# A change to a kernel

A Trainium2 kernel in raw Bass. Each change is traced through the code before it is run; then its result is given, and at the end why.

## The inputs

From the reference program:

~~~python
kernel_name = 'mk_flamingo_gated_d2_seqx_r8_f2ac7b'
~~~

The reference program's inputs, by name, type and shape:

~~~text
x: float32 [64, 128, 128]
ctx_1024: float32 [64, 77, 128]
g_xattn: float32 [2]
g_ffn: float32 [2]
L0_xattn_fm_w: float32 [8, 8]
L0_xattn_fm_b: float32 [8]
L0_xattn_fc_w: float32 [128, 256]
L0_xattn_fc_b: float32 [128]
L0_ffn_router_w: float32 [8, 128]
L0_ffn_actor_w1: float32 [50, 128]
L0_ffn_actor_b1: float32 [50]
L0_ffn_actor_w2: float32 [6, 50]
L0_ffn_actor_b2: float32 [6]
L0_ffn_gate_w: float32 [8, 336, 128]
L0_ffn_up_w: float32 [8, 336, 128]
L0_ffn_down_w: float32 [8, 128, 336]
L1_xattn_Wq: float32 [128, 128]
L1_xattn_bq: float32 [128]
L1_xattn_Wk: float32 [128, 128]
L1_xattn_bk: float32 [128]
L1_xattn_Wv: float32 [128, 128]
L1_xattn_bv: float32 [128]
L1_xattn_Wo: float32 [128, 128]
L1_xattn_bo: float32 [128]
L1_xattn_rel_key_table: float32 [257, 8]
L1_xattn_rel_value_table: float32 [257, 8]
L1_ffn_Wg: float32 [128, 8]
L1_ffn_W1: float32 [8, 128, 256]
L1_ffn_W2: float32 [8, 256, 128]
~~~

## The kernel

This version passes the check below. Parts that the changes do not touch are left out, as marked.

~~~python
from contextlib import ExitStack
from functools import partial
import concourse.bass as bass
from concourse import mybir
F32 = mybir.dt.float32
F16 = mybir.dt.float16
BF16 = mybir.dt.bfloat16
ALU = mybir.AluOpType
ACT = mybir.ActivationFunctionType
AX_X = mybir.AxisListType.X
P = 128
D = 128
KC = 77
NH = 16
HD = D // NH
VSCALE = 1 / 8
FD = 2 * HD
HQ = 4
QW = HQ * KC
EPS = 1e-5
# ... lines 21 to 26 stand in the diff
NE = 8
GB = 4
GT = GB * P
AH = 50
MAX_K = 6
# ... lines 32 to 34 left out
FULL = NE * (I0 // P)
# ... lines 36 to 42 left out
RING = 8
def wait(eng, sem, value):
    if isinstance(value, int) and value <= 0:
        return
    eng.wait_ge(sem, value)
def inside(n, lo, hi):
    return lo <= n < hi if isinstance(n, int) else True
# ... lines 50 to 60 left out
def layernorm_constants(nc, name, stats, mean, rstd, B, shift=None):
    with ExitStack() as ctx:
        def sb(n, w):
            return ctx.enter_context(nc.sbuf_tensor(f"{name}_{n}", [P, w], F32))
# ... lines 65 to 67 left out
        with nc.Block(name=name) as block:
# ... lines 69 to 73 left out
            def _(dve):
# ... lines 75 to 80 left out
                half = [stats[:, :, k] for k in range(6)]
# ... lines 82 to 99 left out
def load_x(nc, B, x, x_all, stats, routers):
    G = 4
    with ExitStack() as ctx:
        loaded = [ctx.enter_context(nc.semaphore(f"x_loaded{g}")) for g in range(G)]
        cleared, filled = (ctx.enter_context(nc.semaphore(n)) for n in ("routers_cleared", "routers_filled"))
        with nc.Block(name="load") as block:
# ... lines 106 to 120 left out
            def _(dve):
                gelu = routers[0]
                nc.vector.memset(gelu.tanh_scale[:, :], GELU_CUBE * (2.0 / 3.141592653589793) ** 0.5).then_inc(filled, 1)
                nc.vector.memset(gelu.half[:, :], 0.5).then_inc(filled, 1)
# ... lines 125 to 132 left out
def feature_attention(nc, B, io, x_all, stats, mean, rstd, xn_shift, ident, gates, ctx_t, weights):
    with ExitStack() as ctx:
        own_semaphores = []
        def sb(n, s, d=F32):
            return ctx.enter_context(nc.sbuf_tensor("a0_" + n, s, d))
        def parts(n, s):
            return [sb(f"{n}_{k}", s, F16) for k in ("high", "low")]
        def ps(n):
            return ctx.enter_context(nc.psum_tensor("a0_" + n, [P, 512], F32))
        def sem(n):
            own_semaphores.append(nc.alloc_semaphore("a0_" + n))
            return own_semaphores[-1]
# ... lines 145 to 169 left out
        mix_ps = [ps(f"mix{p}") for p in range(2)]
        prep_ps, fin_ps = ps("prep"), ps("fin")
# ... lines 172 to 177 left out
        prob_ready, prob_high, prob_low = sem("prob_ready"), sem("prob_high"), sem("prob_low")
        prob_3_whole, prob_3_low = sem("prob_3_whole"), sem("prob_3_low")
        mixed_by_quarter, rden_ready, mixed_ready = sem("mixed_by_quarter"), sem("rden_ready"), sem("mixed_ready")
        mixed_turned, mixed_copied = sem("mixed_turned"), sem("mixed_copied")
        y_ready, x_biased, x_ready = sem("y_ready"), sem("x_biased"), sem("x_ready")
# ... lines 183 to 186 left out
        with nc.Block(name="a0") as block:
# ... lines 188 to 202 left out
            def _(pe):
                def prep_turn(n, p):
                    if inside(n, 0, B):
# ... lines 206 to 208 left out
                        nc.tensor.transpose(prep_ps[:, 0:P], xn[p][:, :], ident[:, :]).then_inc(xn_t, 1)
                def prep_z(n, p):
                    if inside(n, 0, B):
# ... lines 212 to 215 left out
                        for c in range(2):
                            mm = nc.tensor.matmul(prep_ps[:, 256 * c:256 * c + P + KC], fm_w[:, c, :], xc[p][:, :],
                                                  start=True, stop=True)
                        mm.then_inc(z_ready, 1)
                def prep_value(n, p):
                    if inside(n, 0, B):
                        pe.wait_ge(feat_ready, min(n + 2, B) if isinstance(n, int) else n + 2)
                        for c in range(2):
                            mm = nc.tensor.transpose(prep_ps[0:KC, P * c:P * (c + 1)], feat[p][:, c, P:P + KC],
                                                     ident[:, :])
                        mm.then_inc(value_t, 1)
# ... lines 227 to 234 left out
                def turn(n, u):
                    if inside(n, 0, B):
# ... lines 237 to 240 left out
                        else:
                            wait(pe, prob_low, 3 * n + max(u - 1, 0))
                        for h in range(HQ):
                            mm = nc.tensor.transpose(trans_ps[u % 2][0:KC, P * h:P * (h + 1)], prob[u][:, h, :],
                                                     ident[:, :])
                        mm.then_inc(prob_ready, 1)
                def mix(n, p, u):
                    if inside(n, 0, B):
                        if u == 3:
                            pe.wait_ge(prob_3_low, n + 1)
                        else:
                            pe.wait_ge(prob_low, 3 * n + u + 1)
                        if u == 0:
                            pe.wait_ge(value_low, n + 1)
                            wait(pe, mixed_ready, n - 1)
                        for h in range(HQ):
                            head = 4 * u + h
                            for k, (a, b) in enumerate(((0, 0), (0, 1), (1, 0))):
                                mm = nc.tensor.matmul(mix_ps[p][:, head * (FD + 1):(head + 1) * (FD + 1)],
                                                      prob_t[u][a][:, h, :], vfeat[p][b][:, head, :],
                                                      start=(k == 0), stop=(k == 2))
                        mm.then_inc(mixed_by_quarter, 1)
                def fin_turn(n, p):
                    if inside(n, 0, B):
                        pe.wait_ge(mixed_ready, n + 1)
                        wait(pe, x_ready, n)
                        flat = mixed[p][:, :, :].rearrange("q h f -> q (h f)")
                        for c in range(2):
                            mm = nc.tensor.transpose(fin_ps[:, P * c:P * (c + 1)], flat[:, P * c:P * (c + 1)],
                                                     ident[:, :])
                        mm.then_inc(mixed_turned, 1)
                def fin_project(n, p):
                    if inside(n, 0, B):
                        pe.wait_ge(mixed_copied, n + 1)
                        for c in range(2):
                            mm = nc.tensor.matmul(fin_ps[:, 0:D], mixed_t[p][:, c, :], fc_w[:, c, :],
                                                  start=(c == 0), stop=(c == 1))
                        mm.then_inc(y_ready, 1)
# ... lines 279 to 297 left out
            def _(act):
                def copy_xn(n, p):
                    if inside(n, 0, B):
                        act.wait_ge(xn_t, n + 1)
                        wait(act, z_ready, n - 1)
                        nc.scalar.activation(xc[p][:, 0:P], prep_ps[:, 0:P], ACT.Copy).then_inc(xn_copied, 1)
# ... lines 304 to 308 left out
                def high_value(n, p):
                    if inside(n, 0, B):
# ... lines 311 to 313 left out
                        nc.scalar.activation(vfeat[p][0][:, :, 0:FD], v, ACT.Copy, scale=VSCALE).then_inc(value_high, 1)
# ... lines 315 to 318 left out
                def high_prob(n, u):
                    if inside(n, 0, B):
                        act.wait_ge(prob_ready, 4 * n + u + 1)
                        wait(act, mixed_by_quarter, 4 * n + u - 3)
                        nc.scalar.activation(prob_t[u][0][:, :, :],
                                             trans_ps[u % 2][0:KC, :].rearrange("k (h q) -> k h q", h=HQ),
                                             ACT.Copy).then_inc(prob_high, 1)
# ... lines 326 to 414 left out
            def _(dve):
# ... lines 416 to 427 left out
                def row_max(n, u):
                    if inside(n, 0, B):
                        s = score_ps[u % 2][:, 0:QW].rearrange("q (h k) -> q h k", h=HQ)
                        dve.wait_ge(score_ready, 4 * n + u + 1)
                        nc.vector.tensor_reduce(top[u][:, :], s, AX_X, ALU.max).then_inc(top_ready, 1)
                def subtract_max(n, u):
                    if inside(n, 0, B):
                        s = score_ps[u % 2][:, 0:QW].rearrange("q (h k) -> q h k", h=HQ)
                        dve.wait_ge(top_ready, 4 * n + u + 1)
                        wait(dve, prob_ready, 4 * n + u - 3)
                        nc.vector.tensor_tensor(prob[u][:, :, :], s, top[u][:, :].unsqueeze(2).broadcast_to([P, HQ, KC]),
                                                ALU.subtract).then_inc(shifted, 1)
# ... lines 440 to 457 left out
                def divide(n, p):
                    if inside(n, 0, B):
                        m = mix_ps[p][:, 0:NH * (FD + 1)].rearrange("q (h f) -> q h f", h=NH)
                        dve.wait_ge(rden_ready, n + 1)
                        wait(dve, mixed_turned, n - 1)
                        nc.vector.tensor_tensor(mixed[p][:, :, :], m[:, :, 0:FD],
                                                rden[p][:, :].unsqueeze(2).broadcast_to([P, NH, FD]),
                                                ALU.mult).then_inc(mixed_ready, 1)
                def residual(n):
                    if inside(n, 0, B):
                        dve.wait_ge(y_ready, n + 1)
                        dve.wait_ge(x_biased, n + 1)
                        nc.vector.tensor_tensor(x_all[:, n, :], x_all[:, n, :], fin_ps[:, 0:D],
                                                ALU.add).then_inc(x_ready, 1)
                def statistics(n):
                    if inside(n, 0, B):
                        dve.wait_ge(x_ready, n + 1)
                        nc.vector.bn_stats(stats[:, n, :], x_all[:, n, :])
# ... lines 476 to 510 left out
    half = t[:, FULL:FULL + NE // 2, :]
# ... lines 512 to 514 left out
        own = s[2 * P - 2 * R0:2 * P - 2 * R0 + HALF, :, 2, :].rearrange("r (e h) d -> r e h d", h=2)[:, :, h, :]
# ... lines 516 to 521 left out
        def sb(n, s):
            return ctx.enter_context(nc.sbuf_tensor(f"{name}_{n}", s, F32))
        rows = P // stack
# ... lines 525 to 531 left out
        self.bias, self.tanh_scale, self.half = sb("bias", [P, 1]), sb("tanh_scale", [P, 1]), sb("half", [P, 1])
# ... lines 533 to 537 left out
        for own, to in pieces:
# ... lines 539 to 545 left out
def stacked_router(nc, name, B, io, x_all, mean, rstd, ident, x_high, x_low, logits, stack, tables, weights, actor=None):
    G, ROWS = B // GB, P // stack
    S, TURN, XT, XN = G // stack, 4, 2 * stack, 4
    OUT = MAX_K + NE if actor else P
    with ExitStack() as ctx:
        def sb(n, s):
            return ctx.enter_context(nc.sbuf_tensor(f"{name}_{n}", s, F32))
        def ps(n, k):
            return [ctx.enter_context(nc.psum_tensor(f"{name}_{n}{p}", [P, GT], F32)) for p in range(k)]
        def sem(n):
            return ctx.enter_context(nc.semaphore(f"{name}_{n}"))
# ... lines 557 to 559 left out
        rows = [sb(f"rows{p}", [P, GT]) for p in range(2)]
        turn_ps, rows_ps, out_ps = ps("turn_ps", TURN), ps("rows_ps", 2), ps("out_ps", 2)
# ... lines 562 to 580 left out
        with nc.Block(name=name) as block:
# ... lines 582 to 663 left out
            def _(pe):
# ... lines 665 to 681 left out
                def by_token(s):
                    if inside(s, 0, S):
                        pe.wait_ge(rows_ready, s + 1)
                        wait(pe, out_copied, s - 1)
                        for t in range(GB):
                            own = rows[s % 2][:, P * t:P * (t + 1)]
                            if actor:
                                mm = nc.tensor.matmul(out_ps[s % 2][:, stack * OUT * t:stack * OUT * (t + 1)], own,
                                                      w_out[:, :], start=True, stop=True)
                            else:
                                mm = nc.tensor.transpose(out_ps[s % 2][:, OUT * t:OUT * (t + 1)], own, ident[:, :])
# ... lines 693 to 703 left out
            def _(act):
# ... lines 705 to 722 left out
                def copy_rows(s):
                    if not actor and inside(s, 0, S):
                        act.wait_ge(rows_ps_ready, s + 1)
                        wait(act, out_ready, s - 1)
                        nc.scalar.activation(rows[s % 2][:, :], rows_ps[s % 2][:, :], ACT.Copy).then_inc(rows_ready, 1)
# ... lines 728 to 745 left out
def expert_scores(nc, name, B, io, logits, actor, scores, gate, ident=None, s_dram=None, loads=(), loads_in=None):
    with ExitStack() as ctx:
        def sb(n, s):
            return ctx.enter_context(nc.sbuf_tensor(f"{name}_{n}", s, F32))
        probs, rank, cmp_ = sb("probs", [P, B, NE]), sb("rank", [P, B, NE]), sb("cmp", [P, B, NE])
        one, total = sb("one", [P, B]), sb("total", [P, B])
        after = sb("after", [P, NE])
        first, allowed, best = sb("first", [P, MAX_K]), sb("allowed", [P, B]), sb("best", [P, B])
        if s_dram is not None:
            by_expert, turned = sb("by_expert", [P, NE, B]), sb("turned", [P, NE * B])
            turn_ps = ctx.enter_context(nc.psum_tensor(f"{name}_turn_ps", [P, NE * B], F32))
# ... lines 757 to 763 left out
        with nc.Block(name=name) as block:
            @block.sync
            def _(sp):
# ... lines 767 to 771 left out
                if s_dram is not None:
                    sp.wait_ge(turn_copied, 1)
                    rows = s_dram.rearrange("e (n t) -> (e n) t", t=P).rearrange("(c r) t -> r c t", r=P)
# ... lines 775 to 783 left out
            if s_dram is not None:
                @block.tensor
                def _(pe):
                    pe.wait_ge(scores_ready, 1)
                    flat = by_expert[:, :, :].rearrange("q e n -> q (e n)")
                    for c in range(NE * B // P):
                        mm = nc.tensor.transpose(turn_ps[:, P * c:P * (c + 1)], flat[:, P * c:P * (c + 1)], ident[:, :])
# ... lines 791 to 836 left out
def scored_experts(nc, name, B, x_high, x_low, x_all, s_dram, w_in, w_down, stats, tables, staged, staged_in):
    G, M, RING, LAG, BANKS = B // GB, M0, 7, 4, 3
    with ExitStack() as ctx:
        def sb(n, s, d=F32, k=RING):
            return [ctx.enter_context(nc.sbuf_tensor(f"{name}_{n}{j}", s, d)) for j in range(k)]
        def ps(n, k):
            return [ctx.enter_context(nc.psum_tensor(f"{name}_{n}{p}", [P, GT], F32)) for p in range(k)]
        def sem(n):
            return ctx.enter_context(nc.semaphore(f"{name}_{n}"))
# ... lines 846 to 852 left out
        x_ready = sem("x_ready")
# ... lines 854 to 873 left out
        with nc.Block(name=name) as block:
# ... lines 875 to 886 left out
            def _(pe):
# ... lines 888 to 896 left out
                def down(g, p, m):
                    pe.wait_ge(low_ready, M * g + m + 1)
                    if m == 0:
                        wait(pe, x_ready, g - 1)
                    r = m % RING
                    for t in range(GB):
                        own, dst = slice(P * t, P * (t + 1)), y_ps[p][:, D * t:D * (t + 1)]
                        for k, (h, part) in enumerate(((high, 0), (high, 1), (low, 0))):
                            mm = nc.tensor.matmul(dst, h[r][:, own], w_down[part][:, m, :],
                                                  start=(m == 0 and t == 0 and k == 0), stop=(m == M - 1 and k == 2),
                                                  skip_group_check=True)
                    mm.then_inc(down_done, 1)
# ... lines 909 to 916 left out
            def _(act):
                def split(g, p, m):
# ... lines 919 to 921 left out
                    nc.scalar.activation(high[r][:, :], hidden[r][:, :], ACT.Copy).then_inc(high_ready, 1)
# ... lines 923 to 930 left out
                for t32, (t_high, _) in zip(staged, tables):
                    nc.scalar.activation(t_high[:, :, :], t32[:, :, :], ACT.Copy).then_inc(tables_high, 1)
# ... lines 933 to 936 left out
            def _(dve):
# ... lines 938 to 945 left out
                def accumulate(g, p):
                    dve.wait_ge(down_done, M * (g + 1))
                    nc.vector.scalar_tensor_tensor(out=by_group[:, g, :], in0=y_ps[p][:, :], scalar=1.0 / WSCALE,
                                                   in1=by_group[:, g, :], op0=ALU.mult, op1=ALU.add).then_inc(x_ready, 1)
                def statistics(g, p):
                    dve.wait_ge(x_ready, g + 1)
                    for t in range(GB):
                        nc.vector.bn_stats(stats[:, GB * g + t, :], x_all[:, GB * g + t, :])
# ... lines 954 to 985 left out
def experts(nc, name, B, x_high, x_low, x_all, scores, w_in, w_down, rows, per, lag, banks, out=None, stats=None):
    G, M = B // GB, NE * per
    with ExitStack() as ctx:
        def sb(n, s, d=F32):
            return [ctx.enter_context(nc.sbuf_tensor(f"{name}_{n}{k}", s, d)) for k in range(RING)]
        def ps(n, k):
            return [ctx.enter_context(nc.psum_tensor(f"{name}_{n}{p}", [P, GT], F32)) for p in range(k)]
        def sem(n):
            return ctx.enter_context(nc.semaphore(f"{name}_{n}"))
# ... lines 995 to 1000 left out
        x_ready = sem("x_ready")
# ... lines 1002 to 1013 left out
        with nc.Block(name=name) as block:
            @block.tensor
            def _(pe):
                def project(g, m):
                    for k, (wh, wl) in enumerate(w_in):
# ... lines 1019 to 1023 left out
                        mm = nc.tensor.matmul(dst, wh[:, 0, own], x_low[:, g, :], start=False, stop=True)
                    mm.then_inc(in_ready, 1)
                def down(g, m):
                    e, c = m // per, m % per
                    pe.wait_ge(low_ready, M * g + m + 1)
                    if c == 0:
                        wait(pe, x_ready, NE * g + e - 1)
                    for t in range(GB):
                        own, dst = slice(P * t, P * (t + 1)), y_ps[e % 2][:, D * t:D * (t + 1)]
                        parts = [(high, 0), (high, 1), (low, 0)]
                        for k, (h, part) in enumerate(parts):
                            mm = nc.tensor.matmul(dst, h[m % RING][:, own], w_down[part][:, m, :],
                                                  start=(c == 0 and t == 0 and k == 0), stop=(c == per - 1 and k == 2),
                                                  skip_group_check=True)
                    mm.then_inc(down_done, 1)
# ... lines 1039 to 1046 left out
            def _(act):
                def split(g, m):
                    act.wait_ge(hidden_ready, M * g + m + 1)
                    wait(act, down_done, M * g + m + 1 - RING)
                    nc.scalar.activation(high[m % RING][:, :], hidden[m % RING][:, :], ACT.Copy).then_inc(high_ready, 1)
# ... lines 1052 to 1062 left out
            def _(dve):
                def accumulate(g, e):
                    dve.wait_ge(down_done, M * g + per * (e + 1))
                    for t in range(GB):
                        n = GB * g + t
                        wait(dve, x_ready, NE * g + e)
# ... lines 1069 to 1071 left out
                    last.then_inc(x_ready, 1)
                    if e == NE - 1 and stats is not None:
                        dve.wait_ge(x_ready, NE * (g + 1))
# ... lines 1075 to 1103 left out
            if out is not None:
                @block.sync
                def _(sp):
                    def group(g):
                        sp.wait_ge(x_ready, NE * (g + 1))
# ... lines 1109 to 1112 left out
def relative_attention(nc, B, io, x_all, stats, mean, rstd, xn_shift, ident, gates, ctx_t, tables, q_dram, r_dram):
    with ExitStack() as ctx:
        def sb(n, s, d=F32):
            return ctx.enter_context(nc.sbuf_tensor("a1_" + n, s, d))
        def parts(n, s):
            return [sb(f"{n}_{k}", s, F16) for k in ("high", "low")]
        def ps(n):
            return ctx.enter_context(nc.psum_tensor("a1_" + n, [P, 512], F32))
        def sem(n):
            return ctx.enter_context(nc.semaphore("a1_" + n))
        w_q, w_rows, w_k, w_v, key_table, value_table = tables
        w_o, w_out = sb("w_o", [P, D]), parts("w_out", [P, D])
        b_q, b_k, b_v, b_o = sb("b_q", [P, 1]), sb("b_k", [P, 1]), sb("b_v", [P, P]), sb("b_o", [P, D])
        b_rows, head_mask, high_rows = sb("b_rows", [P, D]), sb("head_mask", [P, NH]), sb("high_rows", [P, 1])
        xn = [sb(f"xn{p}", [P, D]) for p in range(2)]
# ... lines 1128 to 1139 stand in the diff
        mixed_t = [parts(f"mixed_t{p}", [P, P]) for p in range(2)]
        top = [sb(f"top{k}", [P, 4]) for k in range(4)]
        sel, bias_rows = sb("sel", [P, P], F16), sb("bias_rows", [P, D], F16)
# ... lines 1143 to 1149 stand in the diff
        q_read = [t.rearrange("(g r) -> g r", r=Q_PITCH)[:, 0:QC * QC * QB * NH]
                  .rearrange("g (b w) -> b g w", w=QC * NH) for t in q_dram]
        r_written = [t.rearrange("(g c) (h d) -> c h g d", c=QC, d=HD) for t in r_dram]
        weights_in, weights_ready, bias_ready = sem("weights_in"), sem("weights_ready"), sem("bias_ready")
# ... lines 1154 to 1156 left out
        xn_ready, xn_t = sem("xn_ready"), sem("xn_t")
        xt_high, xt_low = sem("xt_high"), sem("xt_low")
        proj_ready, proj_high, proj_low = sem("proj_ready"), sem("proj_high"), sem("proj_low")
        rows_low, q_head_ready, bias_split = sem("rows_low"), sem("q_head"), sem("bias_split")
# ... lines 1161 to 1167 stand in the diff
        SCALE = float(HD) ** -0.5
        FIRST, LO, HI, LAST = -4, 4, B - 4, B + 4
        WEIGHTS = [(w_o, "w_o"), (b_q, "b_q"), (b_k, "b_k"), (b_v, "b_v"), (b_o, "b_o"), (b_rows, "b_rows"),
                   (head_mask, "head_mask16"), (high_rows, "high_rows")]
        def products(a, b):
            return [(a[0], b[0]), (a[0], b[1]), (a[1], b[0])]
        with nc.Block(name="a1") as block:
            @block.sync
            def _(sp):
# ... lines 1177 to 1182 left out
                def write_queries(n, p):
                    if inside(n, 0, B):
                        sp.wait_ge(rows_low, n + 1)
                        sp.dma_start(q_written[p], q_parts[p][:, :, :].rearrange("q a (d h) -> q (a d) h", d=HD)
                                     ).then_inc(q_out[p], 16)
                def write_relative(n, p):
                    if inside(n, 0, B):
                        sp.wait_ge(rel_copied, 4 * n + 4)
                        for c in range(QC):
                            sp.dma_start(r_written[p][c], rel_all[p][NH * c:NH * (c + 1), :, HD * c:HD * (c + 1)]
                                         ).then_inc(r_out[p], 16)
                def read_relative(n, p):
                    if inside(n, 0, B):
                        sp.wait_ge(r_out[p], (n - p) * QC * 8 + QC * 16)
                        sp.dma_start(rel[p][:, :, :].rearrange("q h d -> q (h d)"), r_dram[p]).then_inc(r_in[p], 16)
# ... lines 1198 to 1203 left out
            def _(pe):
                def prep_turn(n, p):
                    if inside(n, 0, B):
                        pe.wait_ge(xn_ready, n + 1)
                        wait(pe, proj_low, n)
                        nc.tensor.transpose(prep_ps[:, 0:P], xn[p][:, :], ident[:, :]).then_inc(xn_t, 1)
                def product(dst, a, b):
                    for k, (lhs, rhs) in enumerate(products(a, b)):
                        mm = nc.tensor.matmul(dst, lhs, rhs, start=(k == 0), stop=(k == 2))
                    return mm
                def project(n, p):
                    if inside(n, -2, B):
                        wait(pe, proj_low, n + 2)
# ... lines 1217 to 1229 left out
                def scores(n, p, u):
                    if inside(n, 0, B):
                        if u == 0:
                            pe.wait_ge(q_head_ready, 2 * n + 2)
                            pe.wait_ge(proj_low, n + 2)
                            pe.wait_ge(q_in[p], (n - p) * 8 + 16)
                        wait(pe, shifted, 4 * n + u - 1)
                        for j in range(4):
# ... lines 1238 to 1241 left out
                            for k in range(2):
                                mm = nc.tensor.matmul(dst, q_pos[p][:, g, :], key_table[k][:, 0, window],
                                                      start=False, stop=(k == 1))
                        mm.then_inc(score_ready, 1)
                def turn(n, u):
                    if inside(n, 0, B):
                        pe.wait_ge(exped, 4 * n + u + 1)
                        wait(pe, prob_low, 4 * n + u - 1)
                        for j in range(4):
                            mm = nc.tensor.transpose(trans_ps[u % 2][0:KC, P * j:P * (j + 1)], prob[u][:, j, :],
                                                     ident[:, :])
                        mm.then_inc(prob_ready, 1)
                def relative(n, p, u):
                    if inside(n, 0, B):
                        pe.wait_ge(prob_low, 4 * n + u + 1)
                        wait(pe, rel_copied, 4 * n + u)
                        for j in range(4):
                            g = 4 * u + j
                            for k, (pr, t) in enumerate(products(prob_t[p], value_table)):
# ... lines 1261 to 1286 stand in the diff
                    if inside(n, 0, B):
                        pe.wait_ge(mixed_low, n + 1)
                        for k, (m, w) in enumerate(products(mixed_t[p], w_out)):
                            mm = nc.tensor.matmul(fin_ps[:, 0:D], m[:, :], w[:, :], start=(k == 0), stop=(k == 2))
                        mm.then_inc(y_ready, 1)
                def slot(n, p):
                    o = 1 - p
# ... lines 1294 to 1314 stand in the diff
                pe.wait_ge(w_out_low, 1)
                pe.wait_ge(table_ready, 1)
                pe.wait_ge(bias_split, 5)
                slots(pe, FIRST, LO, HI, LAST, slot)
            @block.scalar
            def _(act):
                act.wait_ge(weights_in, 16 * len(WEIGHTS))
                act.wait_ge(weights_ready, 1)
                nc.scalar.activation(w_out[0][:, :], w_o[:, :], ACT.Copy).then_inc(w_out_high, 1)
# ... lines 1324 to 1328 left out
                def copy_xn(n, p):
                    if inside(n, 0, B):
                        act.wait_ge(xn_t, n + 1)
                        wait(act, proj_ready, n - 1)
                        nc.scalar.activation(xt[p][0][:, :], prep_ps[:, 0:P], ACT.Copy).then_inc(xt_high, 1)
                def high_parts(n, p):
                    o = 1 - p
                    if inside(n, -2, B):
                        act.wait_ge(proj_ready, n + 3)
                        if inside(n + 1, 0, B):
                            wait(act, score_ready, 4 * n)
                            last = nc.scalar.activation(k_t[o][0][:, :], prep_ps[:, K_COLS], ACT.Identity,
                                                        bias=b_k[:, 0:1])
                        if inside(n, 0, B):
                            wait(act, mix_ready, n - 1)
                            last = nc.scalar.activation(value[p][:, :, 0:HD],
                                                        prep_ps[0:KC, V_COLS].rearrange("k (h d) -> k h d", d=HD),
                                                        ACT.Copy)
                        if inside(n + 2, 0, B):
                            wait(act, q_out[p], (n + 2 - p) * 8)
                            nc.scalar.activation(q_parts[p][:, 0, :], prep_ps[:, ROW_COLS], ACT.Copy)
                            wait(act, q_head_ready, 2 * n + 2)
                            last = nc.scalar.activation(q_t[p][0][:, :], prep_ps[:, Q_COLS], ACT.Identity,
# ... lines 1352 to 1362 left out
                def high_prob(n, p, u):
                    if inside(n, 0, B):
                        act.wait_ge(prob_ready, 4 * n + u + 1)
                        wait(act, rel_ready, 4 * n + u - 7)
                        wait(act, mix_ready, n - 1)
                        nc.scalar.activation(prob_t[p][0][:, 4 * u:4 * u + 4, :],
                                             trans_ps[u % 2][0:KC, :].rearrange("k (g r) -> k g r", g=4),
                                             ACT.Copy).then_inc(prob_high, 1)
                def copy_relative(n, p, u):
                    if inside(n, 0, B):
                        act.wait_ge(rel_ready, 4 * n + u + 1)
                        if u == 0:
                            wait(act, r_out[p], (n - p) * QC * 8)
                            wait(act, r_in[p], (n - p) * 8)
                        if u == 3:
# ... lines 1378 to 1383 stand in the diff
                        wait(act, y_ready, n - 1)
                        nc.scalar.activation(mixed_t[p][0][:, :], fin_ps[:, 0:P], ACT.Copy).then_inc(mixed_high, 1)
# ... lines 1386 to 1391 stand in the diff
                    high_prob(n - 1, o, 3)
                    read_queries(n + 1, o)
# ... lines 1394 to 1414 stand in the diff
                def mask_queries(n, p):
                    if inside(n, 0, B):
                        pool.wait_ge(proj_low, n + 1)
                        wait(pool, score_ready, 4 * n - 4)
                        for k in range(2):
                            nc.gpsimd.tensor_tensor(q_head[p][k][:, :, :],
                                                    q_t[p][k][:, :].unsqueeze(2).broadcast_to([P, P, NH]),
                                                    head_mask[:, :].unsqueeze(1).broadcast_to([P, P, NH]),
                                                    ALU.mult).then_inc(q_head_ready, 1)
                def add_relative(n, p):
                    if inside(n, 0, B):
                        pool.wait_ge(summed, n + 1)
                        pool.wait_ge(r_in[p], (n - p) * 8 + 16)
                        nc.gpsimd.tensor_tensor(mixed[p][:, :, :], mixed[p][:, :, :], rel[p][:, :, :],
                                                ALU.add).then_inc(rel_added, 1)
                def divide(n, p):
                    if inside(n, 0, B):
                        pool.wait_ge(rel_added, n + 1)
                        pool.wait_ge(rden_ready, n + 1)
                        nc.gpsimd.tensor_tensor(mixed[p][:, :, :], mixed[p][:, :, :],
                                                rden[p][:, :].unsqueeze(2).broadcast_to([P, NH, HD]),
                                                ALU.mult).then_inc(mixed_ready, 1)
                def add_bias(n):
                    if inside(n, 0, B):
                        pool.wait_ge(xn_ready, n + 1)
# ... lines 1440 to 1449 stand in the diff
                dve.wait_ge(weights_in, 16 * len(WEIGHTS))
                rows_high = bias_rows[:, :]
                nc.vector.tensor_tensor(sel[:, :], ident[:, 0:1].broadcast_to([P, P]), ident[:, 1:2].broadcast_to([P, P]),
                                        ALU.add).then_inc(bias_split, 1)
# ... lines 1454 to 1457 left out
                nc.vector.tensor_scalar(b_rows[:, :], b_rows[:, :], ident[:, 1:2], None, ALU.mult).then_inc(bias_split, 1)
                dve.wait_ge(bias_split, 4)
                nc.vector.scalar_tensor_tensor(out=rows_high, in0=rows_high, scalar=ident[:, 0:1], in1=b_rows[:, :],
# ... lines 1461 to 1469 left out
                nc.vector.tensor_tensor(b_o[:, :], b_o[:, :], fin_ps[:, 0:D], ALU.add).then_inc(weights_ready, 1)
                def low_xn(n, p):
                    if inside(n, 0, B):
                        dve.wait_ge(xt_high, n + 1)
                        nc.vector.tensor_tensor(xt[p][1][:, :], prep_ps[:, 0:P], xt[p][0][:, :],
                                                ALU.subtract).then_inc(xt_low, 1)
                def low_parts(n, p):
                    o = 1 - p
                    if inside(n, -2, B):
                        dve.wait_ge(proj_high, n + 3)
                        if inside(n + 2, 0, B):
                            nc.vector.tensor_tensor(q_parts[p][:, 1, :], prep_ps[:, ROW_COLS], q_parts[p][:, 0, :],
                                                    ALU.subtract).then_inc(rows_low, 1)
                            last = nc.vector.scalar_tensor_tensor(
                                out=q_t[p][1][:, :], in0=prep_ps[:, Q_COLS], scalar=b_q[:, 0:1], in1=q_t[p][0][:, :],
                                op0=ALU.add, op1=ALU.subtract)
                        if inside(n + 1, 0, B):
                            last = nc.vector.scalar_tensor_tensor(
                                out=k_t[o][1][:, :], in0=prep_ps[:, K_COLS], scalar=b_k[:, 0:1], in1=k_t[o][0][:, :],
                                op0=ALU.add, op1=ALU.subtract)
                        if inside(n, 0, B):
                            last = nc.vector.tensor_tensor(value[p][:, :, HD + 1:2 * HD + 1],
                                                           prep_ps[0:KC, V_COLS].rearrange("k (h d) -> k h d", d=HD),
                                                           value[p][:, :, 0:HD], ALU.subtract)
                        last.then_inc(proj_low, 1)
                def row_max(n, u):
                    if inside(n, 0, B):
                        s = score_ps[u % 2][:, 0:4 * KC].rearrange("r (g k) -> r g k", g=4)
                        dve.wait_ge(score_ready, 4 * n + u + 1)
                        nc.vector.tensor_reduce(top[u][:, :], s, AX_X, ALU.max).then_inc(top_ready, 1)
                def subtract_max(n, u):
                    if inside(n, 0, B):
                        s = score_ps[u % 2][:, 0:4 * KC].rearrange("r (g k) -> r g k", g=4)
                        dve.wait_ge(top_ready, 4 * n + u + 1)
                        wait(dve, prob_ready, 4 * n + u - 3)
                        nc.vector.tensor_tensor(prob[u][:, :, :], s, top[u][:, :].unsqueeze(2).broadcast_to([P, 4, KC]),
                                                ALU.subtract).then_inc(shifted, 1)
                def low_prob(n, p, u):
                    if inside(n, 0, B):
                        dve.wait_ge(prob_high, 4 * n + u + 1)
                        own = [t[:, 4 * u:4 * u + 4, :].rearrange("k g r -> k (g r)") for t in prob_t[p]]
                        nc.vector.tensor_tensor(own[1], trans_ps[u % 2][0:KC, :], own[0],
                                                ALU.subtract).then_inc(prob_low, 1)
                def low_mixed(n, p):
                    if inside(n, 0, B):
                        dve.wait_ge(mixed_high, n + 1)
                        nc.vector.tensor_tensor(mixed_t[p][1][:, :], fin_ps[:, 0:P], mixed_t[p][0][:, :],
# ... lines 1517 to 1530 stand in the diff
                    if inside(n, 0, B):
                        dve.wait_ge(y_ready, n + 1)
                        dve.wait_ge(x_biased, n + 1)
                        nc.vector.tensor_tensor(x_all[:, n, :], x_all[:, n, :], fin_ps[:, 0:D],
                                                ALU.add).then_inc(x_ready, 1)
                def statistics(n):
                    if inside(n, 0, B):
                        dve.wait_ge(x_ready, n + 1)
                        nc.vector.bn_stats(stats[:, n, :], x_all[:, n, :])
# ... lines 1540 to 1563 stand in the diff
    with ExitStack() as ctx:
        def sb(n, s):
            return ctx.enter_context(nc.sbuf_tensor(n, s, F32))
        x_all = sb("x_all", [P, B, D])
        stats, mean, rstd = sb("stats", [P, B, 6]), sb("mean", [P, B, 1]), sb("rstd", [P, B, 1])
        xn_shift = sb("xn_shift", [P, B, 1])
        ident, gates = sb("ident", [P, P]), sb("gates", [P, 4])
        table_in = [io["w_q"].unsqueeze(1), io["w_rows"].unsqueeze(1), io["w_k"].unsqueeze(1), io["w_v"].unsqueeze(1),
                    io["key_table"].unsqueeze(1), io["value_table"]]
        ctx_t = [ctx.enter_context(nc.sbuf_tensor(f"ctx_t_{k}", [P, B, KC], F16)) for k in ("high", "low")]
        tables = [[ctx.enter_context(nc.sbuf_tensor(f"table{k}_{part}", list(t.shape), F16)) for part in ("high", "low")]
# ... lines 1575 to 1578 left out
        with nc.Block(name="consts") as block:
            @block.scalar
            def _(act):
                act.dma_start(ident[:, :], io["ident"]).then_inc(consts_in, 16)
# ... lines 1583 to 1586 left out
        x_high = ctx.enter_context(nc.sbuf_tensor("x_high", [P, B // GB, GT], F16))
        x_low = ctx.enter_context(nc.sbuf_tensor("x_low", [P, B // GB, GT], F16))
        logits, scores = sb("logits", [P, B // GB, GB * NE]), sb("scores", [P, B, NE, 1])
        with ExitStack() as layer:
            def parts(n, s):
                return [layer.enter_context(nc.sbuf_tensor(f"{n}_{k}", s, F16)) for k in ("high", "low")]
# ... lines 1593 to 1599 left out
            s_dram = nc.dram_tensor("expert_shares", [NE, B * P], F32).ap()
# ... lines 1601 to 1625 left out
    B = a["x"].shape[0]
# ... lines 1627 to 1682 left out
~~~

## The check

Each version is built for the chip and then run in the instruction-level simulator with its race detector on. The run must end, and the outputs must be finite and agree with the reference within bounds. A version can fail by a data race, a semaphore race, a deadlock, NaN or inf, wrong values, a read of memory that it has not written, or a refusal by the build. The simulator fills memory that was never written with NaN and refuses most reads of bytes that still belong to an earlier tile. The race detector takes semaphore waits and drains, with what follows from them, as order. Queue order serves between TensorE's matmuls and transposes, except in the row-tile case below; on another engine it does not order a compute instruction's write after an earlier compute instruction's read, whatever the distance. It also counts as data races, when nothing orders them, two engines on one PSUM bank and 32-partition quadrant, reads included; two matmuls from different row tiles of one tiling mode into one bank and quadrant; and two Pool instructions in which different Q7 cores both read or both write the same 16 partitions, the cores being counted from each operand's start partition. A wait on an engine's compute instruction covers its earlier compute instructions. Most reads of SBUF or PSUM bytes last written under another tensor's name are refused, padding included.

## Change 1, to the kernel above

~~~diff
--- before.py
+++ after.py
@@ -21,6 +21,7 @@
 QC = 8
 QG = P // QC
 KT = KC + P - QC
+QUARTERS, VW = 4, P // 4
 QB = 2 * HD
 Q_STEP = QC * QB * NH + NH
 Q_PITCH = QC * Q_STEP
@@ -1128,12 +1129,13 @@
         xt = [parts(f"xt{p}", [P, P]) for p in range(2)]
         q_t = [parts(f"q_t{p}", [P, P]) for p in range(2)]
         k_t = [parts(f"k_t{p}", [P, KC]) for p in range(2)]
-        value = [sb(f"value{p}", [KC, NH, 2 * (HD + 1)], F16) for p in range(2)]
+        value = [sb(f"value{p}", [KC, NH, VW], F16) for p in range(2)]
         q_parts = [sb(f"q_parts{p}", [P, 2, D], F16) for p in range(2)]
         q_head = [parts(f"q_head{p}", [P, P, NH]) for p in range(2)]
         q_pos = [sb(f"q_pos{p}", [QC * QB, QG, QC * NH], F16) for p in range(2)]
         prob_t = [parts(f"prob_t{p}", [KC, QG, P]) for p in range(2)]
         rel_all = [sb(f"rel_all{p}", [P, QG, QC * HD]) for p in range(2)]
+        mixed_rows = sb("mixed_rows", [P, QUARTERS, P])
         rel = [sb(f"rel{p}", [P, NH, HD]) for p in range(2)]
         mixed = [sb(f"mixed{p}", [P, NH, HD]) for p in range(2)]
         rden = [sb(f"rden{p}", [P, NH]) for p in range(2)]
@@ -1143,7 +1145,8 @@
         prob = [sb(f"prob{k}", [P, 4, KC]) for k in range(4)]
         score_ps = [ps(f"score{k}") for k in range(2)]
         trans_ps = [ps(f"trans{k}") for k in range(2)]
-        prep_ps, rel_ps, mix_ps, fin_ps = ps("prep"), ps("rel"), ps("mix"), ps("fin")
+        prep_ps, rel_ps, rows_ps, mix_ps = ps("prep"), ps("rel"), ps("rows"), ps("mix")
+        fin_ps = mix_ps
         Q_COLS, K_COLS, V_COLS, ROW_COLS = slice(0, P), slice(P, P + KC), slice(256, 256 + D), slice(384, 384 + D)
         q_written = [t.rearrange("(q r) -> q r", r=Q_STEP)[:, 0:QC * QB * NH]
                      .rearrange("q (b w) -> q b w", w=QC * NH)[:, :, 0:NH] for t in q_dram]
@@ -1161,7 +1164,8 @@
         score_ready, top_ready, shifted, exped = sem("score_ready"), sem("top_ready"), sem("shifted"), sem("exped")
         prob_ready, prob_high, prob_low = sem("prob_ready"), sem("prob_high"), sem("prob_low")
         rel_ready, rel_copied = sem("rel_ready"), sem("rel_copied")
-        mix_ready, rden_ready, summed = sem("mix_ready"), sem("rden_ready"), sem("summed")
+        mix_ready, rows_copied, rows_turned = sem("mix_ready"), sem("rows_copied"), sem("rows_turned")
+        rden_ready, summed = sem("rden_ready"), sem("summed")
         rel_added, mixed_ready = sem("rel_added"), sem("mixed_ready")
         mixed_turned, mixed_high, mixed_low = sem("mixed_turned"), sem("mixed_high"), sem("mixed_low")
         y_ready, x_biased, x_ready = sem("y_ready"), sem("x_biased"), sem("x_ready")
@@ -1261,26 +1265,34 @@
                                 mm = nc.tensor.matmul(rel_ps[:, QC * HD * j:QC * HD * (j + 1)], pr[:, g, :],
                                                       t[:, QC * g:QC * (g + 1), :], start=(k == 0), stop=(k == 2))
                         mm.then_inc(rel_ready, 1)
-                def mix(n, p, half):
-                    if inside(n, 0, B):
-                        if half == 0:
-                            pe.wait_ge(prob_low, 4 * n + 4)
-                            pe.wait_ge(proj_low, n + 3)
-                            wait(pe, summed, n)
-                            wait(pe, rden_ready, n)
+                def mix(n, p):
+                    if inside(n, 0, B):
+                        pe.wait_ge(prob_low, 4 * n + 4)
+                        pe.wait_ge(proj_low, n + 3)
+                        wait(pe, rows_copied, n)
                         by_head = [t[:, :, :].rearrange("k g (c h) -> k (g c) h", h=NH) for t in prob_t[p]]
-                        for h in range(8 * half, 8 * half + 8):
-                            own = mix_ps[:, 2 * (HD + 1) * h:2 * (HD + 1) * (h + 1)]
-                            nc.tensor.matmul(own, by_head[0][:, :, h], value[p][:, h, :], start=True, stop=False,
-                                             skip_group_check=True)
-                            mm = nc.tensor.matmul(own[:, 0:HD + 1], by_head[1][:, :, h], value[p][:, h, 0:HD + 1],
-                                                  start=False, stop=True, skip_group_check=True)
-                        if half == 1:
-                            mm.then_inc(mix_ready, 1)
+                        for u in range(QUARTERS):
+                            own = [rows_ps[VW * j:VW * (j + 1), P * u:P * (u + 1)] for j in range(4)]
+                            for j in range(4):
+                                nc.tensor.matmul(own[j], value[p][:, 4 * u + j, :], by_head[0][:, :, 4 * u + j],
+                                                 start=True, stop=False, skip_group_check=True)
+                            for j in range(4):
+                                mm = nc.tensor.matmul(own[j][0:HD + 1, :], value[p][:, 4 * u + j, 0:HD + 1],
+                                                      by_head[1][:, :, 4 * u + j], start=False, stop=True,
+                                                      skip_group_check=True)
+                        mm.then_inc(mix_ready, 1)
+                def mix_turn(n):
+                    if inside(n, 0, B):
+                        pe.wait_ge(rows_copied, n + 1)
+                        wait(pe, x_ready, n - 1)
+                        for u in range(QUARTERS):
+                            mm = nc.tensor.transpose(mix_ps[:, P * u:P * (u + 1)], mixed_rows[:, u, :], ident[:, :])
+                        mm.then_inc(rows_turned, 1)
                 def fin_turn(n, p):
                     if inside(n, 0, B):
                         pe.wait_ge(mixed_ready, n + 1)
-                        wait(pe, x_ready, n)
+                        pe.wait_ge(summed, min(n + 2, B) if isinstance(n, int) else n + 2)
+                        pe.wait_ge(rden_ready, min(n + 2, B) if isinstance(n, int) else n + 2)
                         nc.tensor.transpose(fin_ps[:, 0:P], mixed[p][:, :, :].rearrange("q h d -> q (h d)"),
                                             ident[:, :]).then_inc(mixed_turned, 1)
                 def fin_project(n, p):
@@ -1294,21 +1306,21 @@
                     scores(n, p, 0)
                     turn(n - 1, 2)
                     project(n, p)
+                    mix_turn(n - 2)
                     relative(n - 1, o, 0)
                     scores(n, p, 1)
                     turn(n - 1, 3)
                     relative(n - 1, o, 1)
-                    fin_project(n - 4, p)
+                    fin_turn(n - 3, o)
                     scores(n, p, 2)
                     turn(n, 0)
                     relative(n - 1, o, 2)
-                    mix(n - 1, o, 0)
+                    fin_project(n - 3, o)
                     prep_turn(n + 3, o)
                     scores(n, p, 3)
                     turn(n, 1)
                     relative(n - 1, o, 3)
-                    mix(n - 1, o, 1)
-                    fin_turn(n - 3, o)
+                    mix(n - 1, o)
                 pe.wait_ge(weights_ready, 2)
                 nc.tensor.matmul(fin_ps[:, 0:D], b_v[:, :], w_o[:, :], start=True, stop=True).then_inc(bias_ready, 1)
                 pe.wait_ge(weights_ready, 3)
@@ -1378,6 +1390,12 @@
                             wait(act, mixed_ready, n - 1)
                         nc.scalar.activation(rel_all[p][:, 4 * u:4 * u + 4, :].rearrange("r g w -> r (g w)"),
                                              rel_ps[:, 0:4 * QC * HD], ACT.Copy).then_inc(rel_copied, 1)
+                def copy_rows(n):
+                    if inside(n, 0, B):
+                        act.wait_ge(mix_ready, n + 1)
+                        wait(act, rows_turned, n)
+                        nc.scalar.activation(mixed_rows[:, :, :].rearrange("r u q -> r (u q)"), rows_ps[:, :],
+                                             ACT.Copy).then_inc(rows_copied, 1)
                 def high_mixed(n, p):
                     if inside(n, 0, B):
                         act.wait_ge(mixed_turned, n + 1)
@@ -1386,6 +1404,7 @@
                 def slot(n, p):
                     o = 1 - p
                     high_prob(n - 1, o, 2)
+                    copy_rows(n - 2)
                     high_parts(n, p)
                     copy_relative(n - 1, o, 0)
                     exp(n, 0)
@@ -1394,21 +1413,20 @@
                     copy_relative(n - 1, o, 1)
                     exp(n, 1)
                     high_prob(n, p, 0)
+                    high_mixed(n - 3, o)
                     copy_relative(n - 1, o, 2)
                     exp(n, 2)
                     copy_xn(n + 3, o)
                     high_prob(n, p, 1)
                     copy_relative(n - 1, o, 3)
                     exp(n, 3)
-                    high_mixed(n - 3, o)
                     normalize(n + 4, p)
                 slots(act, FIRST, LO, HI, LAST, slot)
             @block.gpsimd
             def _(pool):
                 for p in range(2):
-                    for k in range(2):
-                        own = (HD + 1) * k + HD
-                        nc.gpsimd.memset(value[p][:, :, own:own + 1], 1.0 - k)
+                    nc.gpsimd.memset(value[p][:, :, HD:HD + 1], 1.0)
+                    nc.gpsimd.memset(value[p][:, :, 2 * HD + 1:VW], 0.0)
                     last = nc.gpsimd.memset(q_pos[p][:, :, :], 0.0)
                 last.then_inc(cleared, 1)
                 pool.wait_ge(weights_ready, 3)
@@ -1440,10 +1458,10 @@
                         nc.gpsimd.tensor_tensor(x_all[:, n, :], x_all[:, n, :], b_o[:, :], ALU.add).then_inc(x_biased, 1)
                 def slot(n, p):
                     o = 1 - p
+                    add_relative(n - 3, o)
+                    divide(n - 3, o)
                     mask_queries(n + 1, o)
-                    add_relative(n - 3, o)
                     add_bias(n)
-                    divide(n - 3, o)
                 slots(pool, -1, LO, HI, B + 3, slot)
             @block.vector
             def _(dve):
@@ -1517,14 +1535,15 @@
                                                 ALU.subtract).then_inc(mixed_low, 1)
                 def inverse_sum(n, p):
                     if inside(n, 0, B):
-                        m = mix_ps[:, 0:2 * NH * (HD + 1)].rearrange("q (h d) -> q h d", h=NH)
-                        dve.wait_ge(mix_ready, n + 1)
+                        m = mix_ps[:, :].rearrange("q (h w) -> q h w", h=NH)
+                        dve.wait_ge(rows_turned, n + 1)
                         wait(dve, mixed_ready, n - 1)
                         nc.vector.reciprocal(rden[p][:, :], m[:, :, HD]).then_inc(rden_ready, 1)
                 def sum_parts(n, p):
                     if inside(n, 0, B):
-                        m = mix_ps[:, 0:2 * NH * (HD + 1)].rearrange("q (h a d) -> q h d a", h=NH, a=2)
-                        dve.wait_ge(mix_ready, n + 1)
+                        m = mix_ps[:, :].rearrange("q (h w) -> q h w", h=NH)[:, :, 0:2 * (HD + 1)]
+                        m = m.rearrange("q h (a d) -> q h d a", a=2)
+                        dve.wait_ge(rows_turned, n + 1)
                         wait(dve, mixed_turned, n - 1)
                         nc.vector.tensor_reduce(mixed[p][:, :, :], m[:, :, 0:HD, :], AX_X, ALU.add).then_inc(summed, 1)
                 def residual(n):
@@ -1540,24 +1559,24 @@
                 def slot(n, p):
                     o = 1 - p
                     row_max(n, 0)
-                    low_mixed(n - 4, p)
                     subtract_max(n, 0)
                     low_prob(n - 1, o, 2)
+                    row_max(n, 1)
+                    subtract_max(n, 1)
                     inverse_sum(n - 2, p)
-                    row_max(n, 1)
+                    low_parts(n, p)
                     sum_parts(n - 2, p)
-                    subtract_max(n, 1)
                     low_prob(n - 1, o, 3)
-                    residual(n - 4)
-                    low_parts(n, p)
                     row_max(n, 2)
-                    statistics(n - 4)
                     subtract_max(n, 2)
+                    low_mixed(n - 3, o)
                     low_prob(n, p, 0)
+                    low_xn(n + 3, o)
                     row_max(n, 3)
-                    low_xn(n + 3, o)
                     subtract_max(n, 3)
+                    residual(n - 3)
                     low_prob(n, p, 1)
+                    statistics(n - 3)
                 slots(dve, FIRST, LO, HI, LAST, slot)
 def flamingo_kernel(nc, io, out):
     B = io["x"].shape[1]
~~~

### Trace

**Step 1, the hunks.**
- Constants: QUARTERS=4, VW=32.
- `value` widens from 18 to 32 columns per head. New SBUF `mixed_rows` [128,4,128] F32.
- PSUM: a new `rows` bank; `fin_ps = mix_ps`.
- Semaphores `rows_copied` and `rows_turned` are added.
- PE: `mix` now writes `rows_ps` transposed. `mix_turn` is new. `fin_turn` drops `wait(pe, x_ready, n)` and gains waits on `summed` and `rden_ready`. The slot is reordered, and `fin_project` moves from n-4 to n-3.
- ACT: `copy_rows` is new and `high_mixed` moves earlier.
- Pool: the memsets change, and `add_relative` and `divide` come first in the slot.
- DVE: `inverse_sum` and `sum_parts` wait on `rows_turned` and use a 32-wide view. The slot is reordered, with `low_mixed`, `residual` and `statistics` at n-3.

**Step 2, space.** The banks are 2 score + 2 trans + prep, rel, rows, mix = 8, as many as before. SBUF grows by 2·16·14·2 = 896 bytes for `value` and 2048 for `mixed_rows`. The growth is small and the total cannot be formed from the printed lines.

**Step 3, is every column of `value` written?** Columns 0..7 come from `high_parts`, 8 from the memset of 1.0, 9..16 from `low_parts` (`HD + 1:2 * HD + 1`), and 17..31 from the memset of 0.0. All 32 are covered. `cleared` already guarded these memsets and is still incremented after them.

**Step 4, are the `mix` matmuls legal and correctly accumulated?** The stationary operand is [77,32] fp16, the moving one [77,128] fp16, and the output is partitions 32j..32j+31, columns 128u..128u+127. Start partitions 0/32/64/96 are the column tiles. K=77 keeps all four on the same row tile, so no two row tiles meet in the bank. `start=True` clears the bank's bits in quadrant j only (the Trainium skill, PSUM: zero region is bank × written quadrants). In quadrant j the second matmul follows with `start=False` on partitions 0..8 of that quadrant, before the next u's `start=True`. The u=0 group is finished by then and its data is kept. The sums come out as high·high|low plus low·high.

**Step 5, the layout after the turn.** `rows_ps[32j+d, 128u+q]` becomes `mix_ps[q, 128u+32j+d]`, that is head 4u+j at 32·head+d. The view `q (h w)` with h=16 has w=32. Column 8 is the sum; `(a d)` over 18 columns gives high + low. This agrees with the old result. The four fp32 transposes share a bank, but nothing accumulates there.

**Step 6, `rows_ps` and `mixed_rows`.** `mix(n)` waits `rows_copied` ≥ n, so `copy_rows(n-1)` is done. `copy_rows(n)` waits `mix_ready` ≥ n+1 and `rows_turned` ≥ n. `mix_turn(n)` waits `rows_copied` ≥ n+1. All 128 partitions × 512 columns are written before ACT reads them. Both buffers are ordered each way.

**Step 7, deadlock?** In middle slot n, PE's `mix_turn(n-2)` needs `copy_rows(n-2)`, which ACT issues before `high_parts(n)`, and `residual(n-4)`, at the end of DVE slot n-1. That one needs `fin_project(n-4)` of PE slot n-1. `fin_turn(n-3)` needs `sum_parts(n-2)`, which needs that `mix_turn` and `fin_turn(n-4)`; it also needs Pool `divide(n-3)`, now second in its slot, behind `add_relative(n-3)`. DVE `low_mixed(n-3)` needs ACT `high_mixed(n-3)`, behind `high_prob(n, p, 0)`, whose `turn(n, 0)` comes before `fin_project` on PE. No cycle shows.

**Step 8, the shared bank at the start.** `mix_turn(0)` writes in slot 2 and DVE reads it there. In slot 3, `mix_turn(1)` has `wait(pe, x_ready, 0)`, which is skipped. Does anything order `sum_parts(0)` before it? `scores(3, p, 0)` waits `shifted` ≥ 11, which is `subtract_max(2, 2)`, issued after `sum_parts(0)` in DVE slot 2. A wait on an engine's compute instruction covers its earlier compute instructions, so this start is ordered.

**Step 9, the shared bank in the middle.** At slot n, `mix_turn(n-2)` waits `x_ready` ≥ n-3, which is `residual(n-4)`. `fin_turn(n-3)` waits `summed` and `rden_ready` ≥ n-1, so both readers of `mix_turn(n-2)` are done. ACT reads after `mixed_turned`, DVE `low_mixed` after `mixed_high`, `fin_project` after `mixed_low`, and `residual` after `y_ready`. Here the removed `x_ready` ≥ n-3 of `fin_turn(n-3)` is supplied by `mix_turn(n-2)` just before it on PE.

**Step 10, the last trip.** Does that replacement exist for `fin_turn(B-1)`, in slot B+2? There `mix_turn(n - 2)` is `mix_turn(B)`, and `inside(n, 0, B)` is false, so it waits for nothing. The last one, `mix_turn(B-1)` in slot B+1, waited only `x_ready` ≥ B-2, that is `residual(B-3)`. After it PE issues `fin_turn(B-2)`, `fin_project(B-2)`, then `fin_turn(B-1)`. The last writes `fin_ps[:, 0:P]`, which `residual(B-2)` reads.
- `mixed_ready` ≥ B comes from Pool `divide(B-1)`, which waits `rel_added` and `rden_ready`; `add_relative(B-1)` waits `summed` ≥ B and `r_in`.
- `summed` ≥ B and `rden_ready` ≥ B are `sum_parts(B-1)` and `inverse_sum(B-1)`, both in DVE slot B+1 and ahead of `residual(n - 3)` = `residual(B-2)` in the same slot. They do not cover it.
- `fin_project(B-2)` waits `mixed_low` ≥ B-1, also ahead of that residual.
- `r_in` leads to SP reads and `rel_copied` of slot B; the printed waits on that path never name `x_ready`.
- In slot B+2 PE has no `scores`, `turn`, `project`, `relative` or `prep_turn` left, so their waits do not help.

Nothing orders DVE's read before PE's write of the same bank, quadrants and bytes. The old `wait(pe, x_ready, n)` would have asked for `x_ready` ≥ B-1 here. The `min(n + 2, B)` cap handles the tail of `summed`, but not of `x_ready`.

**Step 11, remaining places.** `prep_turn(n+3)` waits `proj_low` ≥ n+3, i.e. `low_parts(n)`, which precedes it in the new DVE order too. `low_xn(n+3)` follows ACT's `copy_xn(n+3)` through `xt_high`. `sum_parts` waits `mixed_turned`, so the write to `mixed[p]` comes after the turn that read it. The preamble's use of `fin_ps` ends in a DVE add before the slots, covered by later waits on DVE. The bodies of `slots` and of SP's slot are left out.

**Step 12, weighing.** Operands, layout and values look right, and no cycle was found. The one fault is the missing order at the tail: `fin_turn(B-1)` against `residual(B-2)` on the merged bank. It holds on every schedule, since no wait covers it, and the race detector should report it as a data race.

Verdict before the run: it fails with a data race (chance of passing: 10 in 100).

### Result

The version failed with a data race.

~~~text
PsumBankConflict: PSUM bank conflict (core 0): PE WRITE(a1_mix) and the earlier DVE READ(a1_mix) both use PSUM bank 7, partitions 0-31, and nothing orders them: the earlier instruction is DVE instruction #3436 and engine PE is only synchronized with DVE instructions through #3435.
Prior Instruction I-11216 : DVE TensorTensor wait:S[a1_x_biased]>=63 out=[dt.float32@x_all_set+7936:[[8192, 128], [1, 128]]] in=[dt.float32@x_all_set+7936:[[8192, 128], [1, 128]], dt.float32@a1_mix_set:[[512, 128], [1, 128]]] op=AluOpType.add  update:S[a1_x_ready]++1
Current Instruction I-9791 :  PE Matmult wait:S[a1_rden_ready]>=64 out=[dt.float32@a1_mix_set:[[512, 128], [1, 128]]] in=[dt.float32@ident_set:[[128, 128], [1, 128]], dt.float32@a1_mixed1_set:[[128, 128], [1, 128]]] start_tensor_calc=True stop_tensor_calc=True is_transpose=True tile_size=(128, 128) tile_position=(0, 0)  update:S[a1_mixed_turned]++1
~~~

## Trying a fix

Step 10 found this fault. DVE's `x_biased` ≥ 63 marks `residual(62)`, #3436, reading `a1_mix`. Restoring `wait(pe, x_ready, n)` there supplies `x_ready` ≥ 63.

~~~diff
--- before.py
+++ after.py
@@ -1292,4 +1292,5 @@
                     if inside(n, 0, B):
                         pe.wait_ge(mixed_ready, n + 1)
+                        wait(pe, x_ready, n)
                         pe.wait_ge(summed, min(n + 2, B) if isinstance(n, int) else n + 2)
                         pe.wait_ge(rden_ready, min(n + 2, B) if isinstance(n, int) else n + 2)
~~~

For `fin_turn(63)` the wait counts `residual(62)`, which stands in DVE slot B+1 and depends on `fin_project(62)`, already issued by PE, so no cycle arises. In earlier slots `mix_turn` has already asked for the same count, so the wait adds no dependency. The conflict appeared in PE's last `fin_turn`, leaving little unchecked but the last projection, its readers and the later stages. Those, and the numerical result, carry the remaining risk. Chance of passing: 93 in 100.

The patched version passed the check.

One clause of the fix's reasoning is loose: the own waits of `fin_turn(63)` reach only as far as `sum_parts(63)`. By the printed slot order #3435 is `low_mixed(62)`, which PE has covered through the wait on `mixed_low` in `fin_project(62)`; the next DVE instruction is `residual(62)`. The run confirms that the restored wait closes the conflict; the patched version was not run on a chip. The patch cures the fault. In earlier slots `mix_turn` already asks for the same count, so it gives up only an overlap in slot B+2, the one that was unsafe. The new bank `rows_ps`, the bank shared by `mix_turn` and `fin_turn`, the transposed `mix` and the new slot order stay.

## Why change 1 failed

The deciding rule is in the check and in the Trainium skill's PSUM page: two engines on one bank and quadrant need an order. Before the change `wait(pe, x_ready, n)` in `fin_turn` kept its write behind the previous residual's read. Both of these accesses go through `fin_ps`, so dropping the wait would have left the last one unordered in a bank of its own too; in the merged bank `mix_turn` supplies the order for every trip but the last. That page gives `PSUM_COLLISION` and wrong read data for an overlap. A chip is exposed to the same harm, though the version was not run on one.

The trace in hindsight. The forecast of a data race was right, and by the real cause. Step 10 decided it, by taking the last trip separately. Step 9 holds for a middle slot: `x_ready` ≥ n-3 covers `residual(n-4)`. The patched version adds only the missing wait and passes, which settles for the simulator the doubts over column tiles in step 4, deadlock in step 7 and space in step 2. Step 2 formed no total, and step 11 left the bodies of `slots` and SP's slot unread; the verdict did not rest on them.

To carry over. When a wait is dropped because a neighbouring guarded call supplies it, trace the slots at the start and the end where that neighbour is out of range, and check whether the access that the wait ordered is still covered there.
